# A change to a kernel

A Trainium2 kernel in raw Bass. Each change is traced through the code before it is run; then its result is given, and at the end why.

## The inputs

From the reference program:

~~~python
kernel_name = 'mk_audio_tower_d1_tok_audfeat1024_r4_ddba73'
~~~

The reference program's inputs, by name, type and shape:

~~~text
x: float32 [16, 256, 128]
L0_tok_W: float32 [256, 640]
L0_tok_b: float32 [256]
L0_tok_gamma: float32 [256]
L0_tok_beta: float32 [256]
L0_tok_running_mean: float32 [256]
L0_tok_running_var: float32 [256]
L0_attn_Wq: float32 [256, 256]
L0_attn_Wk: float32 [256, 256]
L0_attn_Wv: float32 [256, 256]
L0_attn_Wo: float32 [256, 256]
L0_attn_bo: float32 [256]
L0_attn_rel_emb: float32 [32, 16]
L0_ffn_w_gate: float32 [768, 256]
L0_ffn_w_up: float32 [768, 256]
L0_ffn_w_down: float32 [256, 768]
~~~

## The kernel

This version passes the check below. Parts that the changes do not touch are left out, as marked.

~~~python
import itertools
import math
from contextlib import ExitStack
import numpy as np
import concourse.bass as bass
from concourse import mybir
F32, F16, BF16 = mybir.dt.float32, mybir.dt.float16, mybir.dt.bfloat16
I16, U16, I32 = mybir.dt.int16, mybir.dt.uint16, mybir.dt.int32
ALU = mybir.AluOpType
ACT = mybir.ActivationFunctionType
X = mybir.AxisListType.X
ABSMAX = bass.bass_isa.ReduceOp.absmax
B, T, D = 16, 256, 128
CTX = 5
N = T - CTX + 1
TT = N // 2
C = 256
H, DH = 16, 16
KT = C // 128
NP = 256
G = 4
# ... lines 22 to 29 left out
P1_ROWS, P2_ROWS = 65, 66
# ... lines 31 to 43 left out
def audio_tower(nc, x, cw, cb, gamma, beta, rmean, rvar, wq, wk, wv, wo, bo, rel, wg, wu, wd, hot, eyes, out):
    with ExitStack() as ctx:
        def sb(name, shape, dt=F32, scope=None):
            return (scope or ctx).enter_context(nc.sbuf_tensor(name, shape, dt))
        def sem(name):
            return ctx.enter_context(nc.semaphore(name))
        ps = ctx.enter_context(nc.psum_tensor("ps", [128, 8, 512], F32))
        line_t = nc.dram_tensor("line_t", (H, LINE), F32)
        line_n = nc.dram_tensor("line_n", (H, LINE), BF16)
        res = nc.dram_tensor("res", (B, TT, 2 * C), F32)
        up_raw = nc.dram_tensor("up_raw", (CH, 2, 128, UW), F32)
        identf = sb("identf", [128, 128])
        x2t = sb("x2t", [128, B, KT, N])
# ... lines 57 to 61 left out
        amax_x = sb("amax_x", [128, B])
        names = """nhalf_set ff_in0 ff_in1 ff_in2 biasN_in cw_in w_loaded wspread ff_in ffT_ps ff_hi ff_lo consts wamax wall wpow winv_s wdq_s wdq_i wdq_w wT_ps wT_hi wT_lo wabs lines_ps lines_sb
            lines_dram bias_in flipT_ps biasT_r vec_ready rstd_ps cbx_r vec_in ident anti_in var_in pool_init dve_init act_init
            x_in xT_ps xh_r xl_r conv_ps relu_r v1_r h_r hb_r bns_r mv_r ve_r rstd_r nb_r xn_r
            xnT_ps xnh_r xnl_r q_ps k_ps v_ps qh_r ql_r kh_r kl_r va_r stack_in
            p1_ps mx_r mT_ps mneg_r mneg_in p2_ps sb_r exp_r pv_ps osb_r oT_ps rc_r on_r onT_ps onh_r onl_r
            wo_ps h2_r spilled bns2_r mv2_r ve2_r rstd2_r nb2_r nm2_r nm_r xn2_r x2T_ps x2_r ax_r
            xi_r xqh_r xq_r ag_r ared par sc_r ap_r ao_r oq_r oh_r ol_r
# ... lines 70 to 72 left out
        S = {n: sem(n) for n in names}
        def wait(eng, name, count):
            if isinstance(count, int) and count <= 0:
                return
            eng.wait_ge(S[name], count)
# ... lines 78 to 81 left out
        def unregistered(eng, b):
            if not isinstance(b, int):
                eng.wait_ge(S["ident"], 2)
        def valued(eng, count):
            return count if isinstance(count, int) else eng.compute_val(count)
# ... lines 87 to 99 left out
        qS = [sba(f"q_st{i}", [128, H, NP], F16) for i in range(2)]
        kS = [sba(f"k_st{i}", [128, H, NP], F16) for i in range(2)]
        va = [sba(f"va{i}", [128, 2, H, 32]) for i in range(2)]
        qh, ql, kh, kl = (sba(n, [128, 2, NP], F16) for n in ("qh", "ql", "kh", "kl"))
        mneg = sba("mneg", [H, NP], F16)
# ... lines 105 to 112 left out
        xh, xl = sba("xh", [128, T], F16), sba("xl", [128, T], F16)
        h = sba("h", [128, 2, C])
        hall = sba("hall", [128, B, 2 * C])
        bns, bns2 = sba("bns", [128, 2, 6]), sba("bns2", [128, 2, 6])
        mv, mv2 = sba("mv", [128, 2, 2]), sba("mv2", [128, 2, 2])
        ve, ve2 = sba("ve", [128, 2]), sba("ve2", [128, 2])
        rstd, rstd2 = sba("rstd", [128, 2]), sba("rstd2", [128, 2])
        nb, nb2 = sba("nb", [128, 2]), sba("nb2", [128, 2])
        xn, xn2 = sba("xn", [128, 2, C]), sba("xn2", [128, 2, C])
        xnh, xnl = sba("xnh", [128, KT, N], F16), sba("xnl", [128, KT, N], F16)
# ... lines 123 to 125 left out
        osb = sba("osb", [128, G, N])
        rc = sba("rc", [128, 2, H])
        on = sba("on", [128, 2, C])
        onh, onl = sba("onh", [128, KT, N], F16), sba("onl", [128, KT, N], F16)
        x2_f = x2t[:].rearrange("p b k n -> p (b k n)")
        hall_f = hall[:].rearrange("p b n -> p (b n)")
        xn2_f, on_f = (v[:].rearrange("p t c -> p (t c)") for v in (xn2, on))
        pt_f = pt[:].rearrange("p a b n -> p (a b n)")
        sbr_f = sbr[:].rearrange("p a n -> p (a n)")
        osb_f = osb[:].rearrange("p g n -> p (g n)")
        LATE = 4 * 2 * C
        flipT = hall_f[:, LATE:LATE + H * N].rearrange("p (h n) -> p h n", h=H)
# ... lines 138 to 146 left out
        sq_dram = [wq, wk, wv, wo]
# ... lines 148 to 182 left out
        def spread(pe, first, end, bank, at):
            pe.wait_ge(S["wamax"], end)
            for i in range(first, end):
                last = nc.tensor.transpose(ps[:, bank, at + (i - first) * 128:at + (i - first + 1) * 128],
                                           wam[:, i:i + 1].broadcast_to([128, 128]), identf[:])
            last.then_inc(S["wspread"], 1)
        def power(dve, first, end, nth, bank, at):
            cols = slice(first, end)
            dve.wait_ge(S["wspread"], nth)
            nc.vector.tensor_reduce(wal[:, cols],
                                    ps[:, bank, at:at + (end - first) * 128].rearrange("p (i n) -> p i n", n=128),
# ... lines 194 to 219 left out
        def hi_of(act, j):
            if j < len(banks):
                hi, n = bank_dst(banks[j], 0)
                act.wait_ge(S["wT_ps"], j + 1)
                nc.scalar.activation(hi, ps[:, 2 + j, 0:128 * n], ACT.Copy, scale=winv[:, 0:1]
# ... lines 225 to 230 left out
        def lo_of(dve, j):
            if j < len(banks):
# ... lines 233 to 235 left out
                nc.vector.scalar_tensor_tensor(lo, ps[:, 2 + j, 0:128 * n], winv[:, 0:1], hi, ALU.mult, ALU.subtract
# ... lines 237 to 246 left out
        def sp_first(sp):
# ... lines 248 to 258 left out
            sp.dma_start(flipT[0:TT], bass.AP(line_t, 0, [[1, TT], [LINE, H], [1, N]])).then_inc(S["bias_in"], 16)
        def pool_first(pool):
            for t in qS:
# ... lines 262 to 269 left out
        def dve_first(dve):
# ... lines 271 to 278 left out
            for t in (qh, ql, kh, kl):
                nc.vector.memset(t[:, :, N:NP], 0.0).then_inc(S["dve_init"], 1)
            nc.vector.memset(mneg[:, N:NP], 0.0).then_inc(S["dve_init"], 1)
            dve.wait_ge(S["lines_ps"], 2)
            nc.vector.tensor_copy(lt_s[:, TT - 1:LINE], ps[0:H, 0, TT - 1:LINE]).then_inc(S["lines_sb"], 1)
            nc.vector.tensor_copy(ln_s[:, 0:N], ps[0:H, 1, 0:N]).then_inc(S["lines_sb"], 1)
# ... lines 285 to 298 left out
            nc.vector.tensor_tensor(bc[:, 1, :].rearrange("p (j k) -> p j k", k=KT),
                                    bc[:, 1, :].rearrange("p (j k) -> p j k", k=KT),
                                    ps[:, 0, 0:C].rearrange("p (k j) -> p j k", k=KT), ALU.mult
# ... lines 302 to 313 left out
            for t in va:
# ... lines 315 to 319 left out
            act.dma_start(anti, eyes[:, 128:128 + TT]).then_inc(S["anti_in"], 16)
            act.dma_start(var, rvar.rearrange("(p k) -> p k", p=128)).then_inc(S["var_in"], 16)
            for i, v in enumerate(vec_dram):
                dst = bc[:, i, :] if i < 4 else shift
                act.dma_start(dst, bcast(v)).then_inc(S["vec_in"], 16)
            act_step(act, -3, 1)
            act.wait_ge(S["winv_s"], 1)
            for j in range(len(banks)):
                hi_of(act, j)
            act.wait_ge(S["winv_s"], 2)
            for j in range(2):
                hi_of(act, len(banks) + j)
        def pe_first(pe):
            pe.wait_ge(S["consts"], 32)
            for i in range(2):
                nc.tensor.matmul(ps[0:H, i, 0:LINE], rel_s, hot_s[:, i * LINE:(i + 1) * LINE],
                                 start=True, stop=True).then_inc(S["lines_ps"], 1)
            pe.wait_ge(S["ident"], 16)
            pe.wait_ge(S["cw_in"], 16)
            for j, group in enumerate(banks):
                for n, g in enumerate(group):
                    last = nc.tensor.transpose(ps[:, 2 + j, n * 128:(n + 1) * 128], g[0], identf[:])
                last.then_inc(S["wT_ps"], 1)
            pe_step(pe, -3, 1)
            spread(pe, 0, 1, 4, 256)
            pe.wait_ge(S["vec_ready"], 2)
            pe.wait_ge(S["lines_sb"], 4)
            for k in range(KT):
                last = nc.tensor.transpose(ps[:, 0, k * 128:(k + 1) * 128], var[:, k:k + 1].broadcast_to([128, 128]),
                                           identf[:])
            last.then_inc(S["rstd_ps"], 1)
            spread(pe, 1, 5, 5, 0)
        OB, MB = 4, 6
# ... lines 353 to 423 stand in the diff
                while i >= 0:
                    _, name, per, n, off = MISC[r][i]
                    if runs(b - back if isinstance(b, int) else b, off):
                        return wait(pe, name, per * (b - back + off) + n)
                    i -= 1
                i += len(MISC[r])
        def score_free(pe, st, b):
            i = PIECES.index(st) - 4
            for back in range(5):
                while i >= 0:
                    kind, off, n = PIECES[i]
                    if runs(b - back if isinstance(b, int) else b, off):
                        return wait(pe, "sb_r" if kind == "P2" else "mx_r", 12 * (b - back + off) + n + 1)
                    i -= 4
                i += len(PIECES)
        def piece_heads(n):
            g, j = n // 3, n % 3
            if j == 2:
                return range(4 * g, 4 * g + 4), TT
            return range(4 * g + 2 * j, 4 * g + 2 * j + 2), N
        def three(out_ap, pairs):
            todo = []
            for (ah, al), (bh, bl) in pairs:
                todo += [(ah, bh), (al, bh), (ah, bl)]
            for i, (a, w) in enumerate(todo):
                last = nc.tensor.matmul(out_ap, a, w, start=(i == 0), stop=(i == len(todo) - 1))
            return last
        def pe_step(pe, b, par):
            odd = 1 - par
            for st in step_order("pe", b):
# ... lines 454 to 461 stand in the diff
                    for n, g in enumerate(ff_banks[part]):
                        last = nc.tensor.transpose(ps[:, FF_BANK[part], n * 128:(n + 1) * 128], g[0], identf[:])
                    last.then_inc(S["ffT_ps"], 1)
                elif name == "ffspread":
                    wait(pe, "sb_r", 12 * B)
                    spread(pe, 5, 6, 3, 0)
                elif name == "flip":
                    pe.wait_ge(S["bias_in"], 16)
                    pe.wait_ge(S["anti_in"], 16)
                    wait(pe, "biasT_r", part - 1)
                    nc.tensor.matmul(ps[0:TT, OB + part % 2, 0:2 * N], anti[0:TT], flipT[0:TT, 2 * part:2 * part + 2],
                                     start=True, stop=True).then_inc(S["flipT_ps"], 1)
                elif name == "xT":
                    wait(pe, "x_in", 16 * (c + 1))
                    misc_free(pe, name, b)
                    nc.tensor.transpose(bank[:, 0:128], xin[:, 0], identf[:])
                    nc.tensor.transpose(bank[:, 128:256], xin[:, 1], identf[:]).then_inc(S["xT_ps"], 1)
                elif name == "conv":
                    if part == 0:
                        if isinstance(c, int) and c == 0:
                            wait(pe, "wT_lo", LO_CONV)
                        wait(pe, "xh_r", c + 1)
                        wait(pe, "xl_r", c + 1)
                        misc_free(pe, name, b)
                    t = part // 3
                    products = []
                    for i in range(CTX):
                        rows = slice(t * TT + i, t * TT + i + TT)
                        products += [(xh[:, rows], wcT[:, 0, i, :]), (xl[:, rows], wcT[:, 0, i, :]),
                                     (xh[:, rows], wcT[:, 1, i, :])]
                    for i in range(part % 3 * 5, part % 3 * 5 + 5):
                        last = nc.tensor.matmul(bank[0:TT, t * C:(t + 1) * C], *products[i], start=(i == 0),
                                                stop=False)
                    if part % 3 == 2:
                        if isinstance(c, int) and c == 0:
                            wait(pe, "cbx_r", CBX)
                        last = nc.tensor.matmul(bank[0:TT, t * C:(t + 1) * C], ones[:], cbx[:], start=False, stop=True)
                    if part == 5:
                        last.then_inc(S["conv_ps"], 1)
                elif name == "xnT":
                    wait(pe, "xn_r", 2 * (c + 1))
                    misc_free(pe, name, b)
                    for k in range(KT):
                        for t in range(2):
                            last = nc.tensor.transpose(bank[:, k * N + t * TT:k * N + (t + 1) * TT],
                                                       xn[0:TT, t, k * 128:(k + 1) * 128], identf[0:TT, 0:TT])
                    last.then_inc(S["xnT_ps"], 1)
                elif name in ("q", "k"):
                    w = wqT if name == "q" else wkT
                    if part == 0:
                        if isinstance(c, int) and c == 0:
                            wait(pe, "wT_lo", LO_Q if name == "q" else LO_K)
                        wait(pe, "xnh_r", c + 1)
                        wait(pe, "xnl_r", c + 1)
                        misc_free(pe, name, b)
                    cols = slice(part * 128, (part + 1) * 128)
                    todo = [(w[:, 0, k, cols], xnh[:, k]) for k in range(KT)]
                    todo += [(w[:, 0, k, cols], xnl[:, k]) for k in range(KT)]
                    todo += [(w[:, 1, k, cols], xnh[:, k]) for k in range(KT)]
                    for i, (a, v) in enumerate(todo):
                        last = nc.tensor.matmul(bank[:, part * N:(part + 1) * N], a, v, start=(i == 0),
# ... lines 523 to 525 left out
                elif name == "v":
                    if part == 0:
                        if isinstance(c, int) and c == 0:
# ... lines 529 to 531 left out
                    last = three(bank[0:TT, part * C:(part + 1) * C],
                                 [((xnh[:, k, rows], xnl[:, k, rows]), (wvT[:, 0, k], wvT[:, 1, k]))
# ... lines 534 to 536 left out
                elif name == "P1":
                    if part == 0:
                        if isinstance(c, int) and c == 0:
                            wait(pe, "dve_init", INIT)
                            wait(pe, "biasN_in", 16)
                        wait(pe, "stack_in", 96 * (c + 1))
                    score_free(pe, st, b)
                    heads, w = piece_heads(part)
                    qt = slice(0, TT) if w == TT else slice(TT, N)
                    dst = ps[0:TT, score_bank[name, part], 0:2 * N]
                    nc.tensor.matmul(dst, antib[0:TT], biasN[0:TT, heads[0]:heads[-1] + 1, N - w:N],
                                     start=True, stop=True)
                    for n, hd in enumerate(heads):
                        last = nc.tensor.matmul(dst[:, n * w:(n + 1) * w], qS[odd][0:P1_ROWS, hd, qt],
                                                kS[odd][0:P1_ROWS, hd, 0:w], start=False, stop=True,
                                                skip_group_check=True)
                    last.then_inc(S["p1_ps"], 1)
                elif name == "mT":
                    wait(pe, "mx_r", 12 * (c + 1))
                    misc_free(pe, name, b)
                    for t in range(2):
                        last = nc.tensor.matmul(bank[0:H, t * TT:(t + 1) * TT], mx[0:TT, t, :], identf[0:TT, 0:TT],
                                                start=True, stop=True)
                    last.then_inc(S["mT_ps"], 1)
                elif name == "P2":
                    if part == 0:
                        wait(pe, "mneg_in", 16 * (c + 1))
                    score_free(pe, st, b)
                    heads, w = piece_heads(part)
                    kt = slice(TT, N) if w == TT else slice(0, TT)
                    for n, hd in enumerate(heads):
                        last = nc.tensor.matmul(ps[0:TT, score_bank[name, part], n * w:(n + 1) * w],
                                                kS[par][0:P2_ROWS, hd, kt], qS[par][0:P2_ROWS, hd, N - w:N],
                                                start=True, stop=True)
                    last.then_inc(S["p2_ps"], 1)
                elif name == "PV":
                    g, vc = part, va[odd if off else par]
# ... lines 574 to 579 stand in the diff
                                         p[:, i // 2, (i % 2) * N:(i % 2) * N + N], start=True, stop=True,
                                         skip_group_check=True)
                    for i in range(4):
                        last = nc.tensor.matmul(ps[32 * i:32 * i + 32, OB + g % 2, TT:N],
                                                vc[0:TT, 1, 4 * g + i, :], p[:, 2, i * TT:(i + 1) * TT],
                                                start=False, stop=True, skip_group_check=True)
                    last.then_inc(S["pv_ps"], 1)
                elif name in ("OT0", "OT1"):
                    t = int(name[2])
                    wait(pe, "osb_r", 4 * (c + 1))
                    misc_free(pe, name, b)
                    for g in range(G):
                        last = nc.tensor.transpose(bank[0:TT, g * 128:(g + 1) * 128],
                                                   osb[:, g, t * TT:(t + 1) * TT], identf[:])
                    last.then_inc(S["oT_ps"], 1)
                elif name == "onT":
                    wait(pe, "on_r", 2 * (c + 1))
                    misc_free(pe, name, b)
                    for k in range(KT):
                        for t in range(2):
                            last = nc.tensor.transpose(bank[:, k * N + t * TT:k * N + (t + 1) * TT],
                                                       on[0:TT, t, k * 128:(k + 1) * 128], identf[0:TT, 0:TT])
                    last.then_inc(S["onT_ps"], 1)
                elif name == "wo":
                    if part == 0:
                        if isinstance(c, int) and c == 0:
                            wait(pe, "wT_lo", LO_O)
                        wait(pe, "onh_r", c + 1)
                        wait(pe, "onl_r", c + 1)
                        misc_free(pe, name, b)
                    rows = slice(part * TT, (part + 1) * TT)
                    last = three(bank[0:TT, part * C:(part + 1) * C],
                                 [((onh[:, k, rows], onl[:, k, rows]), (woT[:, 0, k], woT[:, 1, k]))
# ... lines 613 to 615 left out
                elif name == "x2T":
                    wait(pe, "xn2_r", 2 * (c + 1))
                    misc_free(pe, name, b)
                    for k in range(KT):
                        for t in range(2):
                            last = nc.tensor.transpose(bank[:, k * N + t * TT:k * N + (t + 1) * TT],
                                                       xn2[0:TT, t, k * 128:(k + 1) * 128], identf[0:TT, 0:TT])
                    last.then_inc(S["x2T_ps"], 1)
        def misc(stage):
            return ps[:, misc_bank[stage], :]
        def whole(ap):
            return ap[:].rearrange("p k n -> p (k n)")
        def hall_of(c):
            return hall[0:TT, c, :] if isinstance(c, int) else hall[0:TT, bass.ds(c, 1), :].rearrange("p a n -> p (a n)")
        def x2t_of(c):
            return x2t[:, c] if isinstance(c, int) else x2t[:, bass.ds(c, 1)].rearrange("p a k n -> p (a k) n")
# ... lines 632 to 651 left out
        def dve_step(dve, b, par):
            for st in step_order("dve", b):
                name, off = st[0], st[1]
                c = b + off
                if name == "ffabs":
                    ff_largest(dve, 0)
                elif name == "ffint":
                    ff_integers(dve, 0)
                elif name == "ffval":
                    ff_values(dve, 0)
                elif name == "ffpow":
# ... lines 663 to 665 left out
                elif name == "fflo":
                    group = ff_banks[st[2]]
                    dve.wait_ge(S["ff_hi"], st[2] + 1)
                    nc.vector.scalar_tensor_tensor(bank_dst(group, 1)[0], ps[:, FF_BANK[st[2]], :],
                                                   winv[:, group[0][4]:group[0][4] + 1], bank_dst(group, 0)[0],
                                                   ALU.mult, ALU.subtract).then_inc(S["ff_lo"], 1)
                elif name == "P2":
# ... lines 673 to 676 left out
                    if isinstance(c, int) and c == 0 and n == 0:
                        wait(dve, "biasT_r", H // 2)
                    nc.vector.tensor_tensor(sbr[0:TT, n % 4].rearrange("p (h w) -> p h w", w=w),
                                            ps[0:TT, score_bank[name, n], 0:2 * N].rearrange("p (h w) -> p h w", w=w),
                                            biasT[0:TT, heads[0]:heads[-1] + 1, 0:w], ALU.add).then_inc(S["sb_r"], 1)
                elif name == "P1":
# ... lines 683 to 687 left out
                    nc.vector.tensor_reduce(mx[0:TT, 0 if w == TT else 1, heads[0]:heads[-1] + 1],
                                            ps[0:TT, score_bank[name, n], 0:2 * N].rearrange("p (h w) -> p h w", w=w),
                                            X, ALU.max).then_inc(S["mx_r"], 1)
                elif name == "xl":
                    wait(dve, "xh_r", c + 1)
                    wait(dve, "conv_ps", c)
                    nc.vector.tensor_tensor(xl[:], misc("xT")[:, 0:T], xh[:], ALU.subtract).then_inc(S["xl_r"], 1)
                elif name in ("stats", "stats2"):
                    if name == "stats":
                        src, m, s6, sfx, ready = h, mv, bns, "", "h_r"
                    else:
                        src, m, s6, sfx, ready = hall_of(c).rearrange("p (t c) -> p t c", t=2), mv2, bns2, "2", "h2_r"
                    unregistered(dve, c)
                    wait(dve, ready, c + 1)
                    wait(dve, f"nb{sfx}_r", c)
                    for t in range(2):
                        nc.vector.bn_stats(s6[0:TT, t], src[0:TT, t]).then_inc(S[f"bns{sfx}_r"], 1)
                    for t in range(2):
                        count = valued(dve, 2 * c + t + 1)
                        unregistered(dve, c)
                        wait(dve, f"bns{sfx}_r", count)
                        nc.vector.bn_aggr(m[0:TT, t], s6[0:TT, t]).then_inc(S[f"mv{sfx}_r"], 1)
                elif name == "xnl":
                    wait(dve, "xnh_r", c + 1)
                    wait(dve, "v_ps", c)
                    nc.vector.tensor_tensor(whole(xnl), misc("xnT")[:, 0:2 * N], whole(xnh), ALU.subtract
                                            ).then_inc(S["xnl_r"], 1)
                elif name in ("ql", "kl"):
                    hi, lo, col = (qh, ql, 0) if name == "ql" else (kh, kl, 1)
                    wait(dve, name[0] + "h_r", c + 1)
                    wait(dve, "stack_in", 96 * c)
                    nc.vector.scalar_tensor_tensor(
                        lo[:, :, 0:N], misc(name[0])[:, 0:2 * N].rearrange("p (m n) -> p m n", m=2),
# ... lines 721 to 727 stand in the diff
                    wait(dve, "rc_r", 2 * c + t + 1)
                    nc.vector.tensor_tensor(on[0:TT, t].rearrange("p (h e) -> p h e", e=DH), src[:, :, 0:DH],
                                            rc[0:TT, t].unsqueeze(2).broadcast_to([TT, H, DH]), ALU.mult
                                            ).then_inc(S["on_r"], 1)
                elif name == "onl":
                    wait(dve, "onh_r", c + 1)
                    wait(dve, "wo_ps", c)
                    nc.vector.tensor_tensor(whole(onl), misc("onT")[:, 0:2 * N], whole(onh), ALU.subtract
                                            ).then_inc(S["onl_r"], 1)
                elif name == "h2":
                    wait(dve, "wo_ps", c + 1)
                    wait(dve, "hb_r", c + 1)
                    nc.vector.scalar_tensor_tensor(hall_of(c), misc("wo")[0:TT], wscale[0:TT, W_O:W_O + 1], hall_of(c),
                                                   ALU.mult, ALU.add).then_inc(S["h2_r"], 1)
                elif name == "ax":
                    wait(dve, "x2_r", c + 1)
                    dst = amax_x[:, c:c + 1] if isinstance(c, int) else amax_x[:, bass.ds(c, 1)]
                    nc.vector.tensor_reduce(dst, x2t_of(c), mybir.AxisListType.XY, ALU.max, apply_absolute_value=True
                                            ).then_inc(S["ax_r"], 1)
        def act_step(act, b, par):
            odd = 1 - par
            for st in step_order("act", b):
                name, off = st[0], st[1]
                c = b + off
                if name == "ffhi":
                    group = ff_banks[st[2]]
                    act.wait_ge(S["winv_s"], 3)
                    act.wait_ge(S["ffT_ps"], st[2] + 1)
                    nc.scalar.activation(bank_dst(group, 0)[0], ps[:, FF_BANK[st[2]], :], ACT.Copy,
                                         scale=winv[:, group[0][4]:group[0][4] + 1]).then_inc(S["ff_hi"], 1)
                elif name == "P2":
                    n = st[2]
                    wait(act, "sb_r", 12 * c + n + 1)
# ... lines 761 to 763 left out
                elif name == "whi":
                    hi_of(act, len(banks) + st[2])
                elif name == "flipT":
                    i = st[2]
                    act.wait_ge(S["flipT_ps"], i + 1)
                    nc.scalar.activation(biasT[0:TT, 2 * i:2 * i + 2].rearrange("p h n -> p (h n)"),
                                         ps[0:TT, OB + i % 2, 0:2 * N], ACT.Copy).then_inc(S["biasT_r"], 1)
                elif name == "osb":
# ... lines 772 to 775 left out
                    nc.scalar.activation(osb[:, g], ps[:, OB + g % 2, 0:N], ACT.Copy).then_inc(S["osb_r"], 1)
                elif name == "xh":
                    wait(act, "xT_ps", c + 1)
                    wait(act, "conv_ps", c)
                    nc.scalar.activation(xh[:], misc("xT")[:, 0:T], ACT.Copy).then_inc(S["xh_r"], 1)
                elif name == "relu":
# ... lines 782 to 784 left out
                    nc.scalar.activation(h[0:TT], misc("conv")[0:TT].rearrange("p (t c) -> p t c", t=2), ACT.Relu,
                                         scale=wscale[0:TT, 0:1]).then_inc(S["relu_r"], 1)
                elif name in ("xn", "xn2"):
                    if name == "xn":
                        src, dst, r, o, sfx, read = h, xn, rstd, nb, "", "xnT_ps"
                    else:
                        src, dst, r, o, sfx, read = (hall_of(c).rearrange("p (t c) -> p t c", t=2), xn2, rstd2, nb2, "2",
# ... lines 792 to 794 left out
                    for t in range(2):
                        nc.scalar.activation(dst[0:TT, t], src[0:TT, t], ACT.Identity, bias=o[0:TT, t:t + 1],
                                             scale=r[0:TT, t:t + 1]).then_inc(S[f"xn{sfx}_r"], 1)
                elif name == "mneg":
                    wait(act, "mT_ps", c + 1)
                    wait(act, "mneg_in", 16 * c)
                    nc.scalar.activation(mneg[:, 0:N], misc("mT")[0:H, 0:N], ACT.Copy, scale=-1.0
                                         ).then_inc(S["mneg_r"], 1)
                elif name == "xnh":
                    wait(act, "xnT_ps", c + 1)
                    wait(act, "v_ps", c)
                    nc.scalar.activation(whole(xnh), misc("xnT")[:, 0:2 * N], ACT.Copy).then_inc(S["xnh_r"], 1)
                elif name in ("qh", "kh"):
                    hi, col = (qh, 0) if name == "qh" else (kh, 1)
                    if isinstance(c, int) and c == 0:
                        wait(act, "dve_init", INIT)
                    wait(act, name[0] + "_ps", c + 1)
                    wait(act, "stack_in", 96 * c)
                    nc.scalar.activation(hi[:, :, 0:N], misc(name[0])[:, 0:2 * N].rearrange("p (m n) -> p m n", m=2),
                                         ACT.Copy, scale=qks[:, col:col + 1]).then_inc(S[name + "_r"], 1)
                elif name == "va":
                    wait(act, "v_ps", c + 1)
                    wait(act, "pv_ps", 4 * (c - 1))
                    nc.scalar.activation(va[odd][0:TT, :, :, 0:DH],
                                         misc("v")[0:TT].rearrange("p (t h e) -> p t h e", t=2, h=H), ACT.Copy,
                                         scale=wscale[0:TT, W_V:W_V + 1]).then_inc(S["va_r"], 1)
                elif name == "onh":
                    wait(act, "onT_ps", c + 1)
                    wait(act, "wo_ps", c)
                    nc.scalar.activation(whole(onh), misc("onT")[:, 0:2 * N], ACT.Copy).then_inc(S["onh_r"], 1)
                elif name == "x2":
                    wait(act, "x2T_ps", c + 1)
                    nc.scalar.activation(x2t_of(c), misc("x2T")[:, 0:2 * N].rearrange("p (k n) -> p k n", k=KT),
                                         ACT.Copy).then_inc(S["x2_r"], 1)
        def pool_norm(pool, c, m, v, r, o, sfx):
            wait(pool, f"mv{sfx}_r", 2 * (c + 1))
            wait(pool, f"xn{sfx}_r", 2 * c)
            nc.gpsimd.tensor_tensor(v[0:TT], m[0:TT, :, 1], epsc[0:TT], ALU.add).then_inc(S[f"ve{sfx}_r"], 1)
            nc.gpsimd.tensor_tensor(o[0:TT], m[0:TT, :, 0], minus[0:TT], ALU.mult).then_inc(S[f"nm{sfx}_r"], 1)
            wait(pool, f"ve{sfx}_r", c + 1)
            nc.gpsimd.tensor_tensor(r[0:TT], v[0:TT], nhalf[0:TT], ALU.pow).then_inc(S[f"rstd{sfx}_r"], 1)
            wait(pool, f"rstd{sfx}_r", c + 1)
# ... lines 837 to 842 stand in the diff
                nc.gpsimd.tensor_tensor(h[0:TT], h[0:TT], bc[0:TT, 1:2, :].broadcast_to([TT, 2, C]), ALU.mult
                                        ).then_inc(S["v1_r"], 1)
                wait(pool, "v1_r", c + 1)
                nc.gpsimd.tensor_tensor(h[0:TT], h[0:TT], bc[0:TT, 2:3, :].broadcast_to([TT, 2, C]), ALU.add
                                        ).then_inc(S["h_r"], 1)
            if runs(b, 2):
                pool_norm(pool, c, mv, ve, rstd, nb, "")
                wait(pool, "h_r", c + 1)
# ... lines 851 to 858 stand in the diff
            src = x[c] if isinstance(c, int) else x[bass.ds(c, 1)].rearrange("a t d -> (a t) d")
# ... lines 860 to 865 stand in the diff
                sp.dma_start(ff_view(0), ff_dram[0]).then_inc(S["ff_in0"], 16)
            if runs(b, 1):
                c = b + 1
                if isinstance(c, int) and c == 0:
                    wait(sp, "pool_init", 2)
                    wait(sp, "dve_init", INIT)
                for nm, dst, parts in (("q", qS[odd], ((qh, (0, 2)), (ql, (1,)))),
                                       ("k", kS[odd], ((kh, (0, 1)), (kl, (2,))))):
                    done = valued(sp, 12 * (c - 1))
                    for (src, rows), ready in zip(parts, ("h_r", "l_r")):
                        wait(sp, nm + ready, c + 1)
                        if ready == "h_r":
                            wait(sp, "p2_ps", done)
                        for i in rows:
                            sp.dma_start(dst[16 * i:16 * i + DH], src[:]).then_inc(S["stack_in"], 16)
            if runs(b, 3):
                load_x(sp, b + 3)
            if runs(b, -1):
                c = b - 1
                unregistered(sp, c)
                wait(sp, "h2_r", c + 1)
                if isinstance(c, int):
                    sp.dma_start(res.ap()[c], hall[0:TT, c, :]).then_inc(S["spilled"], 16)
# ... lines 889 to 898 stand in the diff
            def _(pe):
                pe_first(pe)
                for b in range(-2, 2):
                    pe_step(pe, b, b % 2)
                with pe.Fori(1, 6) as k:
                    for par in range(2):
                        pe_step(pe, 2 * k + par, par)
                for b in range(12, 17):
                    pe_step(pe, b, b % 2)
            @block.vector
            def _(dve):
                dve_first(dve)
                for b in range(-2, 2):
                    dve_step(dve, b, b % 2)
                with dve.Fori(1, 6) as k:
                    for par in range(2):
                        dve_step(dve, 2 * k + par, par)
                for b in range(12, 17):
                    dve_step(dve, b, b % 2)
            @block.scalar
            def _(act):
                act_first(act)
                for b in range(-2, 2):
                    act_step(act, b, b % 2)
                with act.Fori(1, 6) as k:
                    for par in range(2):
                        act_step(act, 2 * k + par, par)
                for b in range(12, 17):
                    act_step(act, b, b % 2)
            @block.gpsimd
            def _(pool):
                pool_first(pool)
                for b in range(-2, 2):
                    pool_step(pool, b, b % 2)
                with pool.Fori(1, 6) as k:
                    for par in range(2):
                        pool_step(pool, 2 * k + par, par)
# ... lines 936 to 938 left out
            def _(sp):
# ... lines 940 to 942 left out
                with sp.Fori(1, 6) as k:
                    for par in range(2):
                        sp_step(sp, 2 * k + par, par)
                for b in range(12, 17):
                    sp_step(sp, b, b % 2)
                sp.wait_ge(S["spilled"], 16 * B)
# ... lines 949 to 952 left out
        scalars = """ax pax ag pag au pau ap pap ao pao t least_g least_u least_p least_o
# ... lines 954 to 972 left out
        SPREAD = ["ax", "ag", "au", "ap", "ao"]
        def spread_at(name):
            i = SPREAD.index(name)
            return ps[:, 6 + i // 4, i % 4 * 128:(i % 4 + 1) * 128]
        def over_partitions(pe, name):
            wait(pe, "ared", SPREAD.index(name) + 1)
            nc.tensor.transpose(spread_at(name), col[name].broadcast_to([128, 128]), identf[:]).then_inc(S["par"], 1)
        def gathered(dve, name):
            wait(dve, "par", SPREAD.index(name) + 1)
# ... lines 982 to 988 left out
        def product(kind, t):
            w, c, hf, half = wgT if kind == "g" else wuT, t // 2, t % 2, place[kind, t] % 2
            for j in range(3):
                m = slice((3 * hf + j) * 128, (3 * hf + j + 1) * 128)
                i = 0
                for wp, xp in ((0, 0), (0, 1), (1, 0)):
                    for k in range(KT):
                        at = c * 2 * XC + xp * XC + k * 2 * N
                        last = nc.tensor.matmul(ps[:, 3 * half + j, 0:2 * N], w[:, wp, k, m], xq[:, at:at + 2 * N],
# ... lines 998 to 1000 left out
        def banks_of(kind, t):
            half = place[kind, t] % 2
            return ps[:, 3 * half:3 * half + 3, 0:2 * N]
# ... lines 1004 to 1050 left out
        def turned(j):
            return ps[:, 6 + j % 2, :]
# ... lines 1053 to 1064 left out
        with nc.Block() as block:
            @block.vector
            def _(dve):
                nc.vector.tensor_reduce(col["ax"], amax_x[:], X, ALU.max).then_inc(S["ared"], 1)
                gathered(dve, "ax")
# ... lines 1070 to 1179 left out
                def finish(c):
                    for bb in range(2):
# ... lines 1182 to 1185 left out
                        nc.vector.scalar_tensor_tensor(y[s][0:TT], ps[0:TT, s, :], col["size_y"][0:TT],
# ... lines 1187 to 1195 left out
            def _(pe):
                over_partitions(pe, "ax")
# ... lines 1198 to 1219 left out
                for c in range(CH):
                    par = c % 2
                    for bb in range(2):
                        s = 2 * par + bb
                        wait(pe, f"y_r{s}", c // 2)
                        for t in range(2):
                            rows = slice(bb * N + t * TT, bb * N + (t + 1) * TT)
                            for m in range(MT):
# ... lines 1228 to 1231 left out
                                for i, (o, w) in enumerate(((oh, 0), (ol, 0), (oh, 1))):
                                    last = nc.tensor.matmul(ps[0:TT, s, t * C:(t + 1) * C], o[par][:, m, rows],
# ... lines 1234 to 1350 left out
def kernel(x, L0_tok_W, L0_tok_b, L0_tok_gamma, L0_tok_beta, L0_tok_running_mean, L0_tok_running_var, L0_attn_Wq,
# ... lines 1352 to 1356 left out
    given = dict(x=x, cw=L0_tok_W, cb=L0_tok_b, gamma=L0_tok_gamma, beta=L0_tok_beta, rmean=L0_tok_running_mean,
                 rvar=L0_tok_running_var, wq=L0_attn_Wq, wk=L0_attn_Wk, wv=L0_attn_Wv, wo=L0_attn_Wo, bo=L0_attn_bo,
# ... lines 1359 to 1363 left out
    out = nc.dram_tensor("out", (B, N, C), F32, kind="ExternalOutput").ap()
# ... lines 1365 to 1367 left out
~~~

## The check

Each version is built for the chip and then run in the instruction-level simulator with its race detector on. The run must end, and the outputs must be finite and agree with the reference within bounds. A version can fail by a data race, a semaphore race, a deadlock, NaN or inf, wrong values, a read of memory that it has not written, or a refusal by the build. The simulator fills memory that was never written with NaN and refuses most reads of bytes that still belong to an earlier tile. The race detector takes semaphore waits and drains, with what follows from them, as order. Queue order serves between TensorE's matmuls and transposes, except in the row-tile case below; on another engine it does not order a compute instruction's write after an earlier compute instruction's read, whatever the distance. It also counts as data races, when nothing orders them, two engines on one PSUM bank and 32-partition quadrant, reads included; two matmuls from different row tiles of one tiling mode into one bank and quadrant; and two Pool instructions in which different Q7 cores both read or both write the same 16 partitions, the cores being counted from each operand's start partition. A wait on an engine's compute instruction covers its earlier compute instructions. Most reads of SBUF or PSUM bytes last written under another tensor's name are refused, padding included.

## Change 1, to the kernel above

~~~diff
--- before.py
+++ after.py
@@ -353,71 +353,56 @@
         def pieces(kind, off, first, end):
             return [(kind, off, n) for n in range(first, end)]
         P2, P1 = pieces("P2", 0, 0, 12), pieces("P1", 1, 0, 12)
-        PE_ORDER = [P2[0], ("k", 1, 0), ("k", 1, 1), P2[1], ("conv", 2, 0), ("PV", -1, 3), P2[2], P2[3],
-                    ("conv", 2, 1), P2[4], ("conv", 2, 2), P2[5], ("OT0", -1, 0), ("conv", 2, 3), ("conv", 2, 4),
-                    ("PV", 0, 0), P1[0], ("OT1", -1, 0), P1[1], ("conv", 2, 5), P1[2], P1[3],
-                    ("onT", -1, 0), P1[4], ("v", 1, 0), P1[5], P1[6], ("wo", -1, 0), P1[7],
-                    ("wo", -1, 1), P1[8], ("v", 1, 1), P1[9], P1[10], ("xT", 3, 0), P1[11], ("PV", 0, 1), ("xnT", 2, 0),
-                    P2[6], P2[7], P2[8], ("mT", 1, 0), ("q", 2, 0), P2[9], ("x2T", -1, 0), P2[10], ("q", 2, 1),
-                    P2[11], ("PV", 0, 2)]
-        DVE_ORDER = [P2[0], P2[1], ("kl", 1), P2[2], P2[3], P2[4], P2[5], ("on", -1, 0), ("ax", -2), P1[0], ("on", -1, 1),
-                     P1[1], P1[2], P1[3], P1[4], ("onl", -1), P1[5], P1[6],
-                     ("stats", 2), P1[7], ("h2", -1), P1[8], P1[9], ("stats2", -1), P1[10], ("xl", 3), P1[11],
-                     ("xnl", 2), P2[6], P2[7], P2[8], P2[9], P2[10], ("ql", 2), P2[11]]
-        ACT_ORDER = [P2[0], ("kh", 1), P2[1], ("osb", -1, 3), P2[2], P2[3], P2[4], P2[5], ("osb", 0, 0),
-                     ("relu", 2), ("onh", -1), ("xn", 2), ("va", 1), ("xh", 3), ("xnh", 2), ("osb", 0, 1), ("xn2", -1),
-                     P2[6], ("mneg", 1), P2[7], P2[8], ("x2", -1), P2[9], ("qh", 2), P2[10], ("osb", 0, 2), P2[11]]
+        PE_ORDER = [("mT", 0, 0), ("q", 1, 0), ("q", 1, 1), ("k", 1, 0), ("k", 1, 1)] + P2[0:4] + [
+                    ("conv", 2, 0), P2[4], ("conv", 2, 1), ("x2T", -1, 0), P2[5], ("conv", 2, 2), P2[6], ("PV", 0, 0),
+                    ("conv", 2, 3), P2[7], ("conv", 2, 4), P2[8], ("conv", 2, 5), P2[9], ("PV", 0, 1), P2[10], P2[11],
+                    ("v", 1, 0), P1[0], ("v", 1, 1), P1[1], ("PV", 0, 2), P1[2], P1[3], ("xT", 3, 0), P1[4],
+                    ("PV", 0, 3), P1[5], P1[6], ("OT0", 0, 0), ("OT1", 0, 0), P1[7], P1[8], ("onT", 0, 0), P1[9],
+                    P1[10], ("xnT", 2, 0), P1[11], ("wo", 0, 0), ("wo", 0, 1)]
+        DVE_ORDER = [("h2", -1), ("stats2", -1), ("ql", 1), ("kl", 1), ("ax", -2)] + P2 + P1[0:4] + [
+                     ("stats", 2), P1[4], P1[5], ("on", 0, 0), P1[6], ("on", 0, 1), P1[7], ("xl", 3), P1[8], P1[9],
+                     ("onl", 0), P1[10], P1[11], ("xnl", 2)]
+        ACT_ORDER = [("mneg", 0), ("qh", 1), ("kh", 1), ("xn2", -1)] + P2[0:3] + [("x2", -1)] + P2[3:7] + [
+                     ("osb", 0, 0)] + P2[7:10] + [("relu", 2)] + P2[10:12] + [
+                     ("osb", 0, 1), ("va", 1), ("osb", 0, 2), ("xh", 3), ("osb", 0, 3), ("xn", 2), ("onh", 0),
+                     ("xnh", 2)]
         FF_BANKS = len(ff_banks)
         FF_BANK = [0, 1, 2]
         FF_DVE = {(-2, ("stats", 2)): [("wlo", 0, 2)], (-1, P1[2]): [("wlo", 0, 3)],
-                  (B - 1, ("stats2", -1)): [("ffabs", 0)], (B, ("on", -1, 1)): [("ffint", 0)],
-                  (B, ("onl", -1)): [("ffval", 0), ("ffpow", 0)],
-                  (B, ("stats2", -1)): [("ax", -2)] + [("fflo", 0, j) for j in range(FF_BANKS)] + [("ax", -1)]}
-        FF_ACT = {(-2, ("relu", 2)): [("whi", 0, 2)],
-                  (-1, ("kh", 1)): [("whi", 0, 3)] + [("flipT", 0, i) for i in range(4)],
-                  (-1, ("relu", 2)): [("flipT", 0, i) for i in range(4, 8)],
-                  (B, ("onh", -1)): [("ffhi", 0, j) for j in range(FF_BANKS)]}
-        FF_PE = {(B, ("onT", -1, 0)): [("ffspread", 0, 0)],
-                 (B, ("wo", -1, 1)): [("ffT", 0, j) for j in range(FF_BANKS)]}
+                  (B - 1, P2[11]): [("ffabs", 0)], (B - 1, ("on", 0, 1)): [("ffint", 0)],
+                  (B - 1, ("onl", 0)): [("ffval", 0), ("ffpow", 0)],
+                  (B, ("stats2", -1)): [("fflo", 0, j) for j in range(FF_BANKS)], (B, ("ax", -2)): [("ax", -1)]}
+        FF_ACT = {(-2, ("relu", 2)): [("whi", 0, 2)], (-1, ("relu", 2)): [("whi", 0, 3)],
+                  (-1, ("va", 1)): [("flipT", 0, i) for i in range(4)],
+                  (-1, ("xh", 3)): [("flipT", 0, i) for i in range(4, 8)],
+                  (B - 1, ("onh", 0)): [("ffhi", 0, j) for j in range(FF_BANKS)]}
+        FF_PE = {(B - 1, ("onT", 0, 0)): [("ffspread", 0, 0)],
+                 (B - 1, ("wo", 0, 1)): [("ffT", 0, j) for j in range(FF_BANKS)]}
         for i in range(8):
             FF_PE[-1, P1[i]] = [("flip", 0, i)]
-        PE_LAST = P2[0:4] + [("PV", -1, 3)] + P2[4:6] + [("OT0", -1, 0), ("PV", 0, 0), P2[6], ("OT1", -1, 0), P2[7],
-                  P2[8], ("onT", -1, 0), ("PV", 0, 1), P2[9], P2[10], P2[11], ("wo", -1, 0), ("wo", -1, 1),
-                  ("PV", 0, 2), ("x2T", -1, 0)]
-        DVE_LAST = P2[0:6] + [("on", -1, 0), P2[6], ("on", -1, 1), P2[7], P2[8], ("ax", -2), ("onl", -1)] + P2[9:12] + [
-                    ("h2", -1), ("stats2", -1)]
-        ACT_LAST = P2[0:2] + [("osb", -1, 3)] + P2[2:6] + [("osb", 0, 0)] + P2[6:9] + [("onh", -1), ("osb", 0, 1)
-                    ] + P2[9:12] + [("osb", 0, 2), ("xn2", -1), ("x2", -1)]
-        LAST = {"pe": PE_LAST, "dve": DVE_LAST, "act": ACT_LAST}
         ORDERS = {"pe": (PE_ORDER, FF_PE), "dve": (DVE_ORDER, FF_DVE), "act": (ACT_ORDER, FF_ACT)}
         def step_order(engine, b):
             order, extra = ORDERS[engine]
             if not isinstance(b, int):
                 return order
-            if b == B - 1:
-                order = LAST[engine]
             todo = []
             for st in order:
                 if runs(b, st[1]):
                     todo += [st] + extra.get((b, st), [])
             return todo
-        MISC = [[("conv", "relu_r", 1, 1, 2), ("v", "va_r", 1, 1, 1), ("xnT", "xnl_r", 1, 1, 2),
-                 ("q", "ql_r", 1, 1, 2)],
-                [("k", "kl_r", 1, 1, 1), ("OT0", "on_r", 2, 1, -1), ("OT1", "on_r", 2, 2, -1),
-                 ("onT", "onl_r", 1, 1, -1), ("wo", "h2_r", 1, 1, -1), ("xT", "xl_r", 1, 1, 3),
-                 ("mT", "mneg_r", 1, 1, 1), ("x2T", "x2_r", 1, 1, -1)]]
+        MISC = [[("q", "ql_r", 1, 1, 1), ("conv", "relu_r", 1, 1, 2), ("xnT", "xnl_r", 1, 1, 2)],
+                [("mT", "mneg_r", 1, 1, 0), ("k", "kl_r", 1, 1, 1), ("x2T", "x2_r", 1, 1, -1), ("v", "va_r", 1, 1, 1),
+                 ("xT", "xl_r", 1, 1, 3), ("OT0", "on_r", 2, 1, 0), ("onT", "onl_r", 1, 1, 0)]]
         misc_at = {m[0]: (r, i) for r, ring in enumerate(MISC) for i, m in enumerate(ring)}
         misc_bank = {name: MB + r for name, (r, i) in misc_at.items()}
+        misc_bank |= {"OT1": OB + 1, "wo": OB}
         PIECES = [st for st in PE_ORDER if st[0] in ("P1", "P2")]
         score_bank = {(kind, n): i % 4 for i, (kind, off, n) in enumerate(PIECES)}
         def runs(b, off):
             return not isinstance(b, int) or 0 <= b + off < B
-        def bank_of(stage, b):
-            return MB if stage == "OT1" and isinstance(b, int) and b >= B - 1 else misc_bank[stage]
         def misc_free(pe, stage, b):
-            if bank_of(stage, b) != misc_bank[stage]:
-                wait(pe, "va_r", B)
-                return wait(pe, "on_r", 2 * (b - 1))
+            if stage not in misc_at:
+                return
             r, i = misc_at[stage]
             i -= 1
             for back in range(5):
@@ -454,8 +439,8 @@
                 name, off = st[0], st[1]
                 part = st[2] if len(st) > 2 else 0
                 c = b + off
-                if name in misc_at:
-                    bank = ps[:, bank_of(name, b), :]
+                if name in misc_bank:
+                    bank = ps[:, misc_bank[name], :]
                 if name == "ffT":
                     wait(pe, "wdq_w", 1)
                     wait(pe, "sb_r", 12 * B)
@@ -574,6 +559,10 @@
                     wait(pe, "exp_r", 12 * c + 3 * (g + 1))
                     wait(pe, "va_r", c + 1)
                     wait(pe, "osb_r", 4 * c + g - 1)
+                    if g == 0:
+                        wait(pe, "h2_r", c)
+                    elif g == 1:
+                        wait(pe, "on_r", 2 * c)
                     p = pt[0:TT, g % 2]
                     for i in range(4):
                         nc.tensor.matmul(ps[32 * i:32 * i + 32, OB + g % 2, 0:N], vc[0:TT, 0, 4 * g + i, :],
@@ -721,7 +710,7 @@
                         qks[:, col:col + 1], hi[:, :, 0:N], ALU.mult, ALU.subtract).then_inc(S[name + "_r"], 1)
                 elif name == "on":
                     t = st[2]
-                    src = ps[0:TT, bank_of(f"OT{t}", b), :].rearrange("p (h e) -> p h e", e=32)
+                    src = misc(f"OT{t}")[0:TT].rearrange("p (h e) -> p h e", e=32)
                     wait(dve, "oT_ps", 2 * c + t + 1)
                     wait(dve, "onT_ps", c)
                     nc.vector.reciprocal(rc[0:TT, t], src[:, :, DH]).then_inc(S["rc_r"], 1)
@@ -837,6 +826,8 @@
             wait(pool, f"nm{sfx}_r", c + 1)
             nc.gpsimd.tensor_tensor(o[0:TT], o[0:TT], r[0:TT], ALU.mult).then_inc(S[f"nb{sfx}_r"], 1)
         def pool_step(pool, b, par):
+            if runs(b, -1):
+                pool_norm(pool, b - 1, mv2, ve2, rstd2, nb2, "2")
             if runs(b, 2):
                 c = b + 2
                 wait(pool, "relu_r", c + 1)
@@ -851,8 +842,6 @@
                 hc = hall_of(c).rearrange("p (t c) -> p t c", t=2)
                 nc.gpsimd.tensor_tensor(hc, h[0:TT], bc[0:TT, 3:4, :].broadcast_to([TT, 2, C]), ALU.add
                                         ).then_inc(S["hb_r"], 1)
-            if runs(b, -1):
-                pool_norm(pool, b - 1, mv2, ve2, rstd2, nb2, "2")
         def load_x(sp, c):
             unregistered(sp, c)
             wait(sp, "xT_ps", c)
@@ -860,6 +849,10 @@
             sp.dma_start(xin[:], src.rearrange("(a p) d -> p a d", p=128)).then_inc(S["x_in"], 16)
         def sp_step(sp, b, par):
             odd = 1 - par
+            if runs(b, 0):
+                unregistered(sp, b)
+                wait(sp, "mneg_r", b + 1)
+                sp.dma_start(qS[par][P1_ROWS:P2_ROWS], mneg[:]).then_inc(S["mneg_in"], 16)
             if isinstance(b, int) and b == B - 1:
                 wait(sp, "p1_ps", 12 * B)
                 wait(sp, "conv_ps", B)
@@ -889,10 +882,6 @@
                 else:
                     sp.dma_start(res.ap()[bass.ds(c, 1)].rearrange("a p n -> (a p) n"),
                                  hall[0:TT, bass.ds(c, 1), :].rearrange("p a n -> p (a n)")).then_inc(S["spilled"], 16)
-            if runs(b, 1):
-                c = b + 1
-                wait(sp, "mneg_r", c + 1)
-                sp.dma_start(qS[odd][P1_ROWS:P2_ROWS], mneg[:]).then_inc(S["mneg_in"], 16)
         INIT = 2 + 2 + 4 + 1 + 1 + 2
         with nc.Block() as block:
             @block.tensor
~~~

### Trace

Step 1. Hunks in order.
- Orders: PE_ORDER, DVE_ORDER and ACT_ORDER are rewritten. mT moves to offset 0, q to 1; OT, onT, wo and on move to 0. The LAST lists go. FF_* are re-keyed. MISC rings change: bank 6 holds q, conv, xnT; bank 7 holds mT, k, x2T, v, xT, OT0, onT. OT1 goes to bank 5 and wo to bank 4.
- `bank_of` is removed; `misc_free` returns for OT1 and wo.
- pe_step: `bank` comes from `misc_bank`.
- PV: waits on h2_r (g=0) and on_r (g=1) are added.
- "on" source: `misc(f"OT{t}")`.
- pool_step: pool_norm for b-1 moves to the front.
- sp_step: the mneg DMA for row 65 moves to the front, target `qS[par]`; the old one is removed.

Step 2. Score banks. PIECES in PE order: P2[0..11], then P1[0..11], so the bank is i%4: P2[n] → n%4, P1[n] → n%4. `score_free` uses index-4: P2[4] waits sb_r 12c+1, P1[0] waits P2[8]'s sb_r, and P2[0] waits P1[8] of the previous step (offset 1, b-1+1=b), mx_r 12b+9. Symbolic b returns at the same entry. Each reader precedes the piece four later, so banks 0..3 are covered.

Step 3. Ring bank 6: q(b+1), conv(b+2), xnT(b+2). In PE order q is first, conv next, xnT late. q's predecessor is xnT of step b-1, chunk b+1: `xnl_r` count b+2. conv waits ql_r for chunk b+1. xnT waits relu_r for b+2. ACT also reads each bank: xnl waits xnh_r, ql waits qh_r, so both readers are covered by the later DVE one. relu is conv's only reader.

Step 4. Ring bank 7 against PE order: mT(0), k(1), x2T(-1), v(1), xT(3), OT0(0), onT(0), the same order. mT waits onT of step b-1: onl_r count b. k waits mneg_r b+1. x2T waits kl_r b+2. v waits x2_r. xT waits va_r. OT0 waits xl_r b+4. onT waits on_r with per 2, n=1: on_r ≥ 2b+1, the t=0 read of bank 7. Each matches its reader.

Step 5. OT1 and wo in PV's banks. OT1 is written to bank 5 after PV part 3 (g%2=1, bank 5). OT1 waits `osb_r` 4(c+1), so all osb reads of bank 5 are complete. wo on bank 4: PV g=2's reader is osb 2, covered by the same earlier wait on PE. PV g=0 of the next step writes bank 4: it waits h2_r ≥ c, that is h2 of chunk c-1. PV g=1 writes bank 5: on_r ≥ 2c covers on of c-1, both halves. Does PV g=0 also wait for osb c-1 part 2? `osb_r` 4c-1 covers it; g=1: 4c. These close.

OT1 of 128 columns × 4 fills bank[0:124, 0:512], one bank; wo fills 2×256 columns. Both fit.

Step 6. Accumulation flags. PV's first matmuls start=True at 32*i, the second start=False on columns TT:N... The printed lines show that the first writes 0:N with start=True, the second accumulates onto TT:N; the quadrant rule holds per quadrant, and the transposes or wo before it leave bits cleared by the new start. Bank 4 with wo: `three` starts at part 1 clear bits of part 0, which is already complete. Fine.

Step 7. Flip at b=-1. flip matmuls use banks OB+part%2 after P1[0..7]; no PV runs at b=-1 (PV offset 0 needs b≥0). FF_PE keys (-1, P1[i]) run as P1 is offset 1. Readers: FF_ACT key (-1, ("va",1)): flipT 0..3, and ("xh",3): 4..7. `flip` part waits biasT_r part-1. In PE order at b=-1: conv, v0, P1[0]+flip0, v1, P1[1]+flip1, P1[2]+flip2 (waits biasT_r 1). ACT's flipT follow va(1), which waits v_ps c+1, after v1: reached. Before va, ACT's relu runs, then whi 3, fine. ACT: va, flipT 0..3, then xh with xT_ps. flip4 waits biasT_r 3, flip5 biasT_r 4. flipT 0..3 need flip 0..3, present before xT. No cycle.

PE's P1[4] needs mx_r of P1[0], DVE: P1[0:4], stats, P1[4]. The DVE's stats(2) at b=-1 needs h_r for chunk 1: Pool after relu_r. Good. In FF_DVE (-1, P1[2]): wlo 3 waits whi 3, ACT's after relu, before va: ACT relu needs conv. Good.

flipT's home is `hall_f[:, LATE:...]` with LATE=4*2*C: chunks 4 upward, H*N=3968 columns, chunks 4..11. hb for chunk 4 is written at b=2. Pool's order against PE's reads of flipT at b=-1: Pool needs relu_r 5, so conv at b=2 after the flips on PE. Closed.

Step 8. First P2 at c=0 waits biasT_r 8 on DVE; ACT issues those at b=-1. Are `winv`, `qks`, `wT_lo` ready earlier? q at offset 1 first runs at b=-1; previously offset 2 first ran at b=-2. The `c == 0` waits LO_Q, LO_K stay. When are the lo values made? whi/wlo 2 is at b=-2 after relu/stats, whi/wlo 3 at b=-1 after relu(2) and P1[2]. Which j is which group is in lines left out (148-246). PE at b=-1 needs wT_lo LO_Q and LO_K at the very front, and LO_V at v(1) before P1[0].
Could one of these need wlo 3? Formerly k(1) at b=-1 preceded P1 and v(1) came between P1[4] and P1[5], P1[8], after P1[2]; whi 3 followed kh at b=-1. So v may have depended on wlo 3 under the former order: whi 3 then wlo 3 after P1[2], then v after P1[4]. Now v(1) stands before P1[0] while wlo 3 sits in DVE after P1[2]. If v needs wlo 3, PE stalls at v, P1[0] never issues, DVE waits P1[0]: deadlock.

Step 9. Can the printed lines settle that? `act_first` runs `hi_of(len(banks)+j)` for j in 0,1; whi 2 and 3 are the later two, so these four chunks after the banks. hi_of's third part at line 225-230 is not shown. `sq_dram = [wq, wk, wv, wo]` gives a square order: q, k, v, o. Four extra jobs and four square matrices: q→0, k→1, v→2, o→3 is the natural reading. Then whi 2 with wlo 2 at b=-2 serves v, and whi 3 serves o, first needed at wo, c=0. Under the earlier order, q at b=-2 needed job 0 before whi 2, k at b=-1 front needed at most job 2, consistent. wlo 2 after stats at b=-2 for v at b=-1. This rests on that order, with the job lines left out; conv is in `banks`, since LO_CONV is needed at b=-2.

Does any wT job use a PSUM bank that conflicts? pe_first uses bank 2+j and `spread` banks 4, 5. pe_first prints weight transposes only for `banks`. The second hi_of form takes its source in lines left out; the squares might be loaded hi-side without transposes. P1[0] now follows v's LO_V wait. The rest is unseen.

Step 10. xnh/xnl lifetime. xnT for chunk b+2 at the end of step b; q, k, v (b+1) at step start and middle. xnh for chunk c waits v_ps c: the count per chunk is one. ACT xnh(b+2) waits v_ps b+2, v of b+1, issued before. q waits xnh_r c+1. OK.

qh overwrite waits stack_in 96c; stack DMA for c=b+1 into qS[odd] waits p2_ps 12(c-1), meaning P2 through chunk b-1, which used qS[odd]. Good: ((b-1) has parity odd). The low halves (`l_r`) rows 16.. come after in SP order. P1(b+1) reads qS[odd] of 65 rows, fine.

Step 11. mneg. mT(0) at step b start needs mx_r 12(b+1), from P1 of step b-1. At b=0 ok. ACT mneg waits mneg_in 16c. SP writes row 65 of qS[par] at step b, waits mneg_r b+1. WAR on that row: P2 of chunk b-2 read qS[par]; stack for chunk b, at step b-1, waited p2_ps for b-1 chunks. SP itself waited, so ordered. Also P1 reads only 65 rows. P2 waits mneg_in 16(b+1). mneg tail and dve_init fine. `sp_step`'s `unregistered(sp, b)` present.
mx: DVE's P1(b+1) writes mx while mT(b) read it: the wait at lines 683-687 is left out; it presumably waits mT_ps c. PE order: mT(b) precedes P1(b+1) on PE, whose p1_ps the DVE waits on, and a wait covers PE's earlier work. Closed.

The SP's loop: does SP blocked on mneg_r b+1 first stall stack? mT(b) → mneg → SP → stack(b+1) needs q(b+1). No cycle. load_x(b+3) waits xT_ps b+3, which is x for chunk b+2, made at step b-1. xT(b+3) at step b needs x_in b+4. Fine.
The B-1 FF load in SP now follows the mneg DMA but waits p1_ps 12B and conv_ps B, both by b=14. It fills some area (qS/kS[odd]?), with its views left out; waits there are unchanged. At b=15 step, par=1, odd=0.

Step 12. DVE h2(-1) opens step b: h2 of chunk b-1, wo at the end of step b-1. hb_r c+1 from Pool at step c-2. PV(0) at step b waits h2_r b: DVE reaches it first at step b. OK. stats2(-1): bns2, needs nb2_r c from Pool. Pool's norm2(b-1) now leads step b, then h(b+2). Pool norm2 waits mv2_r 2b, from DVE at step b front; DVE then P2..., stats(2) needs Pool h_r. No cycle. ACT xn2(-1) waits nb2, after kh; ACT kh needs k_ps, before. PE k needs mneg_r, xnl_r. P2 needs stack_in, mneg_in. kl on DVE is after stats2, which needs h2 → wo_ps. x2T needs xn2, while P2[4] precedes; P2[4] needs P2[0] sb_r: DVE after ax(-2), which needs x2_r for b-2 from step b-1. Good.
ACT: xn2 before P2[0..2], then x2 needs x2T_ps, which follows P2[4] on PE; P2[4] needs sb_r of P2[0] only. sbr has 4 slots: DVE P2[4] waits exp 0, ACT passed. x2 then P2[3]. No cycle. osb 0 after P2[6], PV 0 after P2[6] on PE, needs exp 3. P2[7..9] exp, relu after: conv 5 on PE precedes P2[9], needs no ACT relu. PV1 after P2[9] on PE waits exp 6 and osb_r 4c+0. Good. PV2 waits exp_r 9, osb_r 4c+1; PV3 osb 4c+2. pt slots 2: exp for group 2 (P2[6]) waits pv_ps 1 in left-out lines: PV0 is placed after PE P2[6], needs exp 0..2 only; fine. Exp for P2[9..11] (group 3) needs PV1, which is after P2[9] and before P2[10]. PV1 needs exp 3..5 and osb 0, ACT after P2[6]. Fine. sb_r for P2[10] then follows exp_6: fine.

Step 13. va: ACT va(1) writes va[odd] waits pv_ps 4(c-1)=4b: PV of chunk b-1 done, which used va[odd]. PV(0) uses `va[odd if off else par]` with off=0: par. Chunk b was written at step b-1, whose odd = par. Good.
ACT va follows osb 1; PE xT waits va_r after P1[3] and PV2. ACT: osb1, va, osb2, xh, osb3. osb3 needs PV3, after xT and P1[4]. Good. on(0): DVE after P1[5]; OT0 is after P1[6], which needs mx_r of P1[2]. DVE `on 0` after P1[5], before P1[6]; PE OT0 needs osb 3 and xl_r b+4 (misc_free). DVE order: on 0, P1[6], on 1, P1[7], **xl(3)** after. PE OT0 waits xl_r ≥ b+4, but DVE's xl(b+3) stands after on(0), which waits oT_ps from OT0. OT0's ring predecessor is xT ("xl_r",1,1,3): count = 1*(b-0+3)+1 = b+4, and runs(b,3) for b ≤ 12. xl is only issued after on 0. This is a cycle: PE at OT0 waits xl(b+3); DVE at on 0 waits OT0.

Step 14. Rechecking xl's place: DVE_ORDER tail is `("stats", 2), P1[4], P1[5], ("on", 0, 0), P1[6], ("on", 0, 1), P1[7], ("xl", 3), P1[8]`. At b=0 (static, prologue): PE OT0 → misc_free: r=1, i=5, i-1=4 → xT, runs(0,3) true, returns wait xl_r ≥ 4. xl increments xl_r once per chunk; chunks 0..2 give 3 by the end of b=-1 (chunk 2 at b=-1). The fourth is xl at b=0, behind on 0 on the same queue. `on` waits oT_ps ≥ 1, from OT0 alone. Neither proceeds. At b=-1, on and OT0 do not run, so the first stall is b=0. Bank 7 does hold xT then, so the wait is not spurious.

Step 15. Weighing. The banks, PV waits and mneg path hold by the printed lines; the weight-job order is unseen. The cycle at b=0 between OT0's wait on xl_r 4 and on's wait on oT_ps 1 is certain on every schedule, in printed code. Forecast: the run hangs at step b=0, PE at OT0 and Vector at `on` half 0, with the others draining behind them.

Verdict before the run: it deadlocks (chance of passing: 3 in 100).

### Result

The version deadlocked.

~~~text
DeadlockException: Deadlock detected!
simulate(): machine quiescent with 47 timeline(s) still parked — deadlock:
  core 0 I-2679: parked on SemWait { wait: SyncWait { sync_type: semaphore, id: 177, ant_name: Some("oT_ps"), wait_mode: sem_ge_imm, wait_value: Some(1), wait_reg: None }, receive_overhead_ns: 7 }
  core 0 I-3780: parked on SemWait { wait: SyncWait { sync_type: semaphore, id: 180, ant_name: Some("onT_ps"), wait_mode: sem_ge_imm, wait_value: Some(1), wait_reg: None }, receive_overhead_ns: 8 }
  core 0 I-4546: parked on SemWait { wait: SyncWait { sync_type: semaphore, id: 187, ant_name: Some("mv2_r"), wait_mode: sem_ge_imm, wait_value: Some(2), wait_reg: None }, receive_overhead_ns: 35 }
[cut]
~~~

## Trying a fix

Steps 13 and 14 name it. I-2679, parked on `oT_ps` 1, is the Vector's `on` half 0 at b=0; `xl_r` 4 waits behind it. PE's line is cut. The repair must issue `("xl", 3)` before `("on", 0, 0)`; bank 7's guard is needed and stays.

~~~diff
--- before.py
+++ after.py
@@ -361,5 +361,5 @@
                     P1[10], ("xnT", 2, 0), P1[11], ("wo", 0, 0), ("wo", 0, 1)]
         DVE_ORDER = [("h2", -1), ("stats2", -1), ("ql", 1), ("kl", 1), ("ax", -2)] + P2 + P1[0:4] + [
-                     ("stats", 2), P1[4], P1[5], ("on", 0, 0), P1[6], ("on", 0, 1), P1[7], ("xl", 3), P1[8], P1[9],
+                     ("stats", 2), P1[4], P1[5], ("xl", 3), ("on", 0, 0), P1[6], ("on", 0, 1), P1[7], P1[8], P1[9],
                      ("onl", 0), P1[10], P1[11], ("xnl", 2)]
         ACT_ORDER = [("mneg", 0), ("qh", 1), ("kh", 1), ("xn2", -1)] + P2[0:3] + [("x2", -1)] + P2[3:7] + [
~~~

PE issues `xT` after `P1[3]`, and `xh` needs only work before OT0, so `xl` completes and releases OT0. At b=-1, `xh` follows flipT 3, whose flip precedes `xT`; no new cycle appears. Reaching `oT_ps` also shows that the weight order passed v. The risk is a hidden race or stall in later steps, above all around the `ff` work at b=15, whose left-out waits are unseen. Passing is more likely than not. Chance of passing: 77 in 100.

The patched version passed the check.

The run confirms that the cycle is gone and that no later step, the `ff` work at b=15 included, trips the check; the patched version was not run on a chip. The patch cures the fault and leaves the rings and every wait in place. On Vector, `on` 0, `P1[6]`, `on` 1 and `P1[7]` now come after `xl`.

## Why change 1 failed

The deciding rule is the code's: a wait on one engine is never met when the increment sits on another engine's in-order queue behind a wait that only work after the blocked wait can meet. The earlier kernel was safe because OT0's ring predecessor was k, and `("kl", 1)` preceded `("on", -1, 0)` in DVE_ORDER. The Trainium skill's page "Debugging Trainium Hangs" lists unsatisfiable waits as a cause of hangs, so a chip would hang too (not run).

The trace in hindsight. The cause was reached. Steps 13 and 14 decided it, and their counts recompute.

False statements: step 5, "bank[0:124, 0:512]": TT is 252/2 = 126, so 126 rows. Step 7, "H*N=3968": 16·252 = 4032; chunks 4 to 11 still follow. Step 12, "PV1 needs exp 3..5 and osb 0": PV1 waits `osb_r` 4c, which counts the `osb` work through chunk c-1 only; PV2 is the first that needs osb 0 of its own chunk, as step 12 itself counts with 4c+1. No cycle follows from either reading.

Step 9 guessed the weight jobs and bank use from left-out lines; step 11's mx wait and step 12's `pt` wait are unseen too. The patched version leaves all of these alone and passes, so none of them fails this check. The deadlock suspected in step 8, v waiting on wlo 3, is absent from the patched version, where v still stands before `P1[0]` and wlo 3 after `P1[2]`.

To carry over. When stage orders and buffer rings are rewritten together, check for each ring entry that the releasing instruction of its predecessor stands, on its own queue, before any instruction that waits, directly or through other engines, on the new entry's result.
